# A change to a kernel

A Trainium2 kernel in raw Bass. Each change is traced through the code before it is run; then its result is given, and at the end why.

## The inputs

From the reference program:

~~~python
kernel_name = 'mk_flamingo_gated_d1_seqx_r8_ed53b6'
~~~

The reference program's inputs, by name, type and shape:

~~~text
x: float32 [32, 64, 256]
ctx_2048: float32 [32, 64, 256]
mask_BxS2_bk0: bool [32, 64]
g_xattn: float32 [1]
g_ffn: float32 [1]
L0_ffn_gate_w: float32 [16, 256]
L0_ffn_w1: float32 [16, 352, 256]
L0_ffn_w2: float32 [16, 256, 176]
L0_ffn_shared_w1: float32 [704, 256]
L0_ffn_shared_w2: float32 [256, 352]
~~~

## The kernel

This version passes the check below. Parts that the changes do not touch are left out, as marked.

~~~python
from contextlib import ExitStack
import concourse.bass as bass
from concourse import mybir
B, S, M, D = 32, 64, 64, 256
P = 128
N = B * S
T = N // P
BT = P // S
KC = D // P
G = 4
NGRP = T // G
GT = G * P
E, I, TOPK = 16, 176, 6
IC = 2
IR = I // IC
SI = 352
SC = -(-SI // P)
W1C = KC * 2 * I
ROW = D + E
U = 8
R = 4
ST = (TOPK * N + E * (P - 1)) // P
SW = -(-ST // U) * U
EPS = 1e-5
MASKED = -1e30 * D ** 0.5
AHEAD = 3
C_IDENT, C_IOTA, C_TRI, C_K128, C_ID1, C_PAD, C_END = 0, 128, 256, 384, 400, 416, 417
RAW2 = 3
LATE2 = 6
BY_POOL2 = (0, 1, 2, 3)
HOT = 4
def srows(c):
    return min(P, SI - c * P)
def sparse_block(nc, x, ctx_n, ctx_t, mask, gates, gate_w, w1, w1s, w2, w2s, consts, sel, out):
    f32, f32r, f16 = mybir.dt.float32, mybir.dt.float32r, mybir.dt.float16
    u8, i32, u32 = mybir.dt.uint8, mybir.dt.int32, mybir.dt.uint32
    ALU, ACT, AX = mybir.AluOpType, mybir.ActivationFunctionType, mybir.AxisListType
    rows_dram = nc.dram_tensor("rows_dram", (N + P, ROW), f32, kind="Internal").ap()
    sums = [nc.dram_tensor(f"sum_{k}", (N + P, D), f32, kind="Internal").ap() for k in "xy"]
    with ExitStack() as stack:
        def sem(name):
            return stack.enter_context(nc.semaphore(name))
        def allocator(s):
            return lambda name, shape, dt=f32: s.enter_context(nc.sbuf_tensor(name, shape, dt))
        sb = allocator(stack)
# ... lines 46 to 50 left out
        y = sb("y", [P, G, D])
        chosen = sb("chosen", [P, T, E], f16)
        slot_ids = sb("slot_ids", [P, SW], u32)
        tile_expert = sb("tile_expert", [1, SW], i32)
        gather_ids, scatter_ids = sb("gather_ids", [P, R], u32), sb("scatter_ids", [P, R], u32)
        iotas, tri = sb("iotas", [P, P, TOPK], f16), sb("tri", [P, P], f16)
        ones, zeros16 = sb("ones", [P, P], f16), sb("zeros16", [P, (T + 1) * E], f16)
        tiles_of, expert_of = sb("tiles_of", [P, E]), sb("expert_of", [P, 2])
        prefix = sb("prefix", [P, 2, 8 + E])
        wide = sb("wide", [P, 2, T * E])
        base = sb("base", [P, 2, E])
        places = sb("places", [P, T, 8])
        place_bits = sb("place_bits", [P, 3, T * 8], i32)
        tile_no, slot_no = sb("tile_no", [P, T, 8], f16), sb("slot_no", [P, T, 8], f16)
        first = ExitStack()
        sb = allocator(first)
        RAWC = max(W1C, SC * D)
        raw = sb("raw", [P, 4, RAWC])
        ctx_in, ctxT_in = sb("ctx_in", [P, G, D]), sb("ctxT_in", [P, G, KC, P])
        xn, xnT = sb("xn", [P, G, D]), sb("xnT", [P, G, KC, P])
        probs, probsT = sb("probs", [P, G, P]), sb("probsT", [P, G, P])
        W1sh, W1sl = sb("W1sh", [P, KC, 2 * SI], f32r), sb("W1sl", [P, KC, 2 * SI], f32r)
        W2sh, W2sl = sb("W2sh", [P, SC, D], f32r), sb("W2sl", [P, SC, D], f32r)
        gate_parts_r = sb("gate_parts_r", [P, KC, 2, E], f32r)
        Gh, Gl = gate_parts_r[:, :, 0, :], gate_parts_r[:, :, 1, :]
        raw_gate = sb("raw_gate", [P, KC, E])
        mask_words = sb("mask_words", [BT, T, P // 4], i32)
        mask_in = mask_words[:, :, :].bitcast(u8)
        any_valid, selector = sb("any_valid", [BT, T]), sb("selector", [BT, P])
        bias, selector_r = sb("bias", [BT, T, P], f32r), sb("selector_r", [BT, P], f32r)
        valid_gate = sb("valid_gate", [P, T])
        x_in = sb("x_in", [P, 2, G, D])
        stats, moments = sb("stats", [P, 2, G, 6]), sb("moments", [P, 2, G, 2])
        newton, eps, shift = sb("newton", [P, 2, 8, G]), sb("eps", [P, G]), sb("shift", [P, G])
        small = sb("small", [P, 8, G])
        router = sb("router", [P, 3, G, E])
        rsmall = sb("rsmall", [P, 4, G])
        top8 = sb("top8", [P, G, 8])
        act_s = sb("act_s", [P, 2, GT])
        hsh, hsl = sb("hsh", [P, SC, GT], f32r), sb("hsl", [P, SC, GT], f32r)
        zero = sb("zero", [P, ROW])
        first.close()
        HOT_BYTES = 2 * HOT * TOPK * (P + 2 * SW)
        hot = ExitStack()
        sb = allocator(hot)
        hot_slot = sb("hot_slot", [P, HOT, P, TOPK], f16)
        hot_tile01 = sb("hot_tile01", [P, HOT, SW, TOPK], f16)
        hot_tile = sb("hot_tile", [P, HOT, SW, TOPK], f16)
        hot.close()
        later = ExitStack()
        sb = allocator(later)
        gated, hidden = sb("gated", [P, 2, I]), sb("hidden", [P, 2, I])
        hTh, hTl = sb("hTh", [IR, 2, IC, P], f32r), sb("hTl", [IR, 2, IC, P], f32r)
        sb("hot_rest", [P, HOT_BYTES // 4 - 4 * I - 4 * IC * P])
        raw2 = sb("raw2", [IR, RAW2, 2, IC * D])
        W2h, W2l = sb("W2h", [IR, E, IC, D], f32r), sb("W2l", [IR, E, IC, D], f32r)
        later.close()
        last = ExitStack()
        sb = allocator(last)
        part = sb("part", [P, NGRP, 2, G, D])
        last.close()
        bank = stack.enter_context(nc.psum_tensor("bank", [P, 8, 512], f32))
        xnT_ps = bank[:, 0:2, :].rearrange("p b (t c n) -> p (b t) c n", t=2, c=KC)
        read_ps = bank[:, 0:2, :].rearrange("p b (t n) -> p (b t) n", t=2)
        score_ps = bank[:, 2, :].rearrange("p (t n) -> p t n", t=G)
        x2T_ps = [bank[:, b, :].rearrange("p (t c n) -> p t c n", t=2, c=KC) for b in (0, 1)]
        logit_ps, last_logit_ps = (bank[:, b, 0:G * 2 * E].rearrange("p (t q e) -> p t q e", t=G, q=2) for b in (3, 2))
        outs_ps = [bank[:, b, :].rearrange("p (t n) -> p t n", t=2) for b in (3, 6)]
        gate_ps, up_ps = [bank[:, 4, :], bank[:, 6, :]], [bank[:, 5, :], bank[:, 7, :]]
        valid_ps = bank[:, 7, 0:T]
        rank_ps = bank[:, 0, 0:(T + 1) * E].rearrange("p (t e) -> p t e", e=E)
        inverse_ps = bank[:, 1, 0:SW]
        expert_ps = bank[0:1, 2, 0:P]
        gT_ps, gu_ps, hT_ps, y_ps = bank[:, 0:2, :], bank[:, 2:4, :], bank[:, 4:6, :], bank[:, 6:8, :]
        consts_in, x_arrived, ctx_arrived = sem("consts_in"), sem("x_arrived"), sem("ctx_arrived")
        raw_in = [sem(f"raw_in_{k}") for k in range(4)]
        raw2_in = [sem(f"raw2_in_{k}") for k in range(RAW2)]
        x2_stored, rows_stored, weights_stored, pads_stored = (
            sem("x2_stored"), sem("rows_stored"), sem("weights_stored"), sem("pads_stored"))
        shared_stored = [sem("shared_stored_0"), sem("shared_stored_1")]
        gates_made, valid_reduced, valid_spread, valid_made, bias_made, routing_consts, zero_made, gate_parts = (
            sem("gates_made"), sem("valid_reduced"), sem("valid_spread"), sem("valid_made"), sem("bias_made"),
            sem("routing_consts"), sem("zero_made"), sem("gate_parts"))
# ... lines 134 to 137 left out
        high2_made, low2_made = sem("high2_made"), [sem("low2_by_vector"), sem("low2_by_pool")]
# ... lines 139 to 146 left out
        logits_done, logits_shifted, route_exp, weights_made = (
            sem("logits_done"), sem("logits_shifted"), sem("route_exp"), sem("weights_made"))
        s_up_done, s_tanh_made, s_act_made, s_high_made, s_low_made, s_last_low_made = (
            sem("s_up_done"), sem("s_tanh_made"), sem("s_act_made"), sem("s_high_made"), sem("s_low_made"),
            sem("s_last_low_made"))
        s_down_done, s_out_made = sem("s_down_done"), sem("s_out_made")
        ranked, places_made = sem("ranked"), sem("places_made")
# ... lines 154 to 169 left out
        def wait(eng, s, value):
            if not (isinstance(value, int) and value <= 0):
                eng.wait_ge(s, value)
        def groups(eng, body):
            body(0)
            with eng.Fori(1, NGRP - 2) as n:
                body(n)
            body(NGRP - 2, front=False)
        def slot_tiles(eng, step, turn=None):
            turn = turn or (lambda i: None)
            experts = turn(0)
            for k in range(U):
                step(k, k, 0, experts)
            last = ST // U
            with eng.Fori(1, last) as i:
                experts = turn(i)
                for k in range(U):
                    step(i * U + k, k, i, experts)
            experts = turn(last)
            for k in range(ST - last * U + AHEAD):
                step(last * U + k, k, last, experts)
        turns_made = [0]
        def turn_experts(eng, i, before):
            turns_made[0] += 1
            regs = [eng.alloc_register(f"expert_{turns_made[0]}_{q}") for q in range(before + U)]
            eng.load(regs, tile_expert[0:1, bass.ds(i * U - before, len(regs))])
            return {q - before: bass.RuntimeValue.of_register_unchecked(reg, min_val=0, max_val=E - 1)
                    for q, reg in enumerate(regs)}
        def high2(act, q):
            act.wait_ge(raw2_in[q % RAW2], 16 * (q // RAW2 + 1))
            nc.scalar.copy(W2h[:, 2 * q:2 * q + 2, :, :].rearrange("p e c n -> p (e c n)"),
                           raw2[:, q % RAW2, :, :].rearrange("p e n -> p (e n)")).then_inc(high2_made, 1)
        def low2(eng, engine, q):
            eng.wait_ge(high2_made, q + 1)
            at = slice(2 * q, 2 * q + 2)
            engine.tensor_tensor(W2l[:, at, :, :].rearrange("p e c n -> p (e c n)"),
                                 raw2[:, q % RAW2, :, :].rearrange("p e n -> p (e n)"),
                                 W2h[:, at, :, :].bitcast(f32).rearrange("p e c n -> p (e c n)"),
                                 ALU.subtract).then_inc(low2_made[q in BY_POOL2], 1)
        def shared_low(eng, engine, g, c):
            eng.wait_ge(s_high_made, 3 * g + c + 1)
            r = srows(c)
            engine.tensor_tensor(hsl[0:r, c, :], act_s[0:r, c % 2, :], hsh[0:r, c, :].bitcast(f32), ALU.subtract
                                 ).then_inc(s_low_made if c < 2 else s_last_low_made, 1)
        @block.sync
        def _(sp):
            def load_x(g):
                wait(sp, moments_made[0], g)
                wait(sp, x2_stored, (g - 1) * 16)
                wait(sp, x2n_made, g - 1)
                sp.dma_start(x_in[:, g % 2, :, :],
                             x[bass.ds(g * GT, GT), :].rearrange("(t p) d -> p t d", p=P)).then_inc(x_arrived, 16)
            def load_ctx(g):
                wait(sp, readout_done, g)
                sp.dma_start(ctxT_in[:, :, :, :], ctx_t[:, bass.ds(g * G, G), :, :]).then_inc(ctx_arrived, 16)
                sp.dma_start(ctx_in[:, :, :], ctx_n[bass.ds(g * GT, GT), :].rearrange("(t p) d -> p t d", p=P)
                             ).then_inc(ctx_arrived, 16)
            def load_piece(k, src, cols, made):
                wait(sp, low_made, made)
                sp.dma_start(raw[:, k, 0:cols], src).then_inc(raw_in[k], 16)
            def store_x2(g):
                sp.wait_ge(moments_made[1], g + 1)
                sp.dma_start(sums[0][bass.ds(g * GT, GT), :].rearrange("(t p) d -> p t d", p=P),
                             x_in[:, g % 2, :, :]).then_inc(x2_stored, 16)
            def store_x2n(g):
                sp.wait_ge(x2n_made, g + 1)
                sp.dma_start(rows_dram[bass.ds(g * GT, GT), 0:D].rearrange("(t p) d -> p t d", p=P),
                             rows[:, :, 0:D]).then_inc(rows_stored, 16)
            def store_weights(g):
                sp.wait_ge(weights_made, g + 1)
                sp.dma_start(rows_dram[bass.ds(g * GT, GT), D:ROW].rearrange("(t p) d -> p t d", p=P),
                             rows[:, :, D:ROW]).then_inc(weights_stored, 16)
            def store_shared(g, h):
                sp.wait_ge(s_out_made, 2 * g + h + 1)
                sp.dma_start(sums[1][bass.ds(g * GT + h * 2 * P, 2 * P), :].rearrange("(t p) d -> p t d", p=P),
                             y[:, 2 * h:2 * h + 2, :]).then_inc(shared_stored[h], 16)
            def second_weights(pieces):
                sp.wait_ge(moments_made[1], NGRP)
                for q in pieces:
                    if q >= RAW2:
                        before = q - RAW2
                        pool = before in BY_POOL2
                        sp.wait_ge(low2_made[pool], sum((p in BY_POOL2) == pool for p in range(before + 1)))
                    sp.dma_start(raw2[:, q % RAW2, :, :], w2[:, 2 * q:2 * q + 2, :]).then_inc(raw2_in[q % RAW2], 16)
            load_x(0)
            for dst, src in ((const[:, :], consts), (mask_words[:, :, :], mask), (selector[:, :], sel),
# ... lines 256 to 271 left out
            load_x(2)
            load_piece(2, w1[3, :, :], W1C, 3)
            def body(n):
                for k in range(4):
                    sp.wait_ge(low_made, n * 4 + 4 + k)
                    sp.dma_start(raw[:, (3 + k) % 4, 0:W1C], w1[n * 4 + 4 + k, :, :]).then_inc(raw_in[(3 + k) % 4], 16)
                    if k == 1 and n + 2 < NGRP:
                        load_ctx(n + 2)
                store_x2(n + 1)
                store_x2n(n + 1)
                if n + 3 < NGRP:
                    load_x(n + 3)
                store_weights(n)
                store_shared(n, 0)
                store_shared(n, 1)
            for n in range(NGRP - 1):
                body(n)
            second_weights(range(RAW2))
            store_weights(NGRP - 1)
            store_shared(3, 0)
            store_shared(3, 1)
            second_weights(range(RAW2, E // 2))
            for k in range(R):
                sp.wait_ge(scattered[k], 16 * len(range(k, ST, R)))
            for g in range(NGRP):
                for a in range(2):
                    sp.dma_start(part[:, g, a, :, :],
                                 sums[a][g * GT:(g + 1) * GT, :].rearrange("(t p) d -> p t d", p=P)
                                 ).then_inc(parts_in[g], 16)
            for g in range(NGRP):
                sp.wait_ge(summed, g + 1)
                sp.dma_start(out[g * GT:(g + 1) * GT, :].rearrange("(t p) d -> p t d", p=P),
                             part[:, g, 0, :, :]).then_inc(out_stored, 16)
            sp.wait_ge(out_stored, 16 * NGRP)
        @block.tensor
        def _(pe):
            def split_product(dst, lh, ll, rh, rl, start, stop):
                nc.tensor.matmul(dst, lh, rh, start=start, stop=False)
                nc.tensor.matmul(dst, lh, rl, start=False, stop=False)
                return nc.tensor.matmul(dst, ll, rh, start=False, stop=stop)
            def transpose_xn(g):
                pe.wait_ge(xn_made, g + 1)
                wait(pe, moments_made[1], g)
                for t in range(G):
                    for c in range(KC):
                        end = nc.tensor.transpose(xnT_ps[:, t, c, :], xn[:, t, c * P:(c + 1) * P], identity)
                end.then_inc(xnT_done, 1)
# ... lines 319 to 329 left out
            def transpose_probs(g):
                pe.wait_ge(exp_made, g + 1)
                for t in range(G):
                    end = nc.tensor.transpose(score_ps[:, t, :], probs[:, t, :], identity)
                end.then_inc(probsT_done, 1)
            def readout(g):
                pe.wait_ge(probsT_made, g + 1)
                for t in range(G):
                    end = nc.tensor.matmul(read_ps[:, t, :], probsT[:, t, :], ctx_in[:, t, :], start=True, stop=True)
                end.then_inc(readout_done, 1)
            def transpose_x2n(g, h):
                pe.wait_ge(xnT_made, min(g + 2, NGRP) if isinstance(g, int) else g + 2)
                pe.wait_ge(x2n_made, g + 1)
                for t in range(2):
                    for c in range(KC):
                        end = nc.tensor.transpose(x2T_ps[h][:, t, c, :], rows[:, 2 * h + t, c * P:(c + 1) * P], identity)
                end.then_inc(x2T_done, 1)
            def logits(g, into=logit_ps):
                pe.wait_ge(xTl_made, 2 * g + 2)
                if into is logit_ps:
                    wait(pe, s_out_made, 2 * g - 1)
                for t in range(G):
                    for n, (a, c) in enumerate((a, c) for a in (xTh, xTl) for c in range(KC)):
                        end = nc.tensor.matmul(into[:, t, :, :], a[:, c * GT + t * P:c * GT + (t + 1) * P],
                                               gate_parts_r[:, c, :, :], start=n == 0, stop=n == 2 * KC - 1)
                end.then_inc(logits_done, 1)
            def shared_up(g, c, parts=(0, 1)):
                pe.wait_ge(xTl_made, 2 * g + 2)
                if c == 1:
                    wait(pe, s_out_made, 2 * g)
                wait(pe, s_act_made, 3 * g + c - 1)
                r = srows(c)
                for dst, at in [((gate_ps[c % 2], 0), (up_ps[c % 2], SI))[q] for q in parts]:
                    for k in range(KC):
                        a = slice(at + c * P, at + c * P + r)
                        tok = slice(k * GT, (k + 1) * GT)
                        end = split_product(dst[0:r, :], W1sh[:, k, a], W1sl[:, k, a], xTh[:, tok], xTl[:, tok],
                                            k == 0, k == KC - 1)
                if 1 in parts:
                    end.then_inc(s_up_done, 1)
            def shared_down(g, h):
                pe.wait_ge(s_low_made, 2 * g + 2)
                pe.wait_ge(s_last_low_made, g + 1)
                if h == 0:
                    pe.wait_ge(route_exp, g + 1)
                else:
                    pe.wait_ge(s_act_made, 3 * g + 2)
                for t in range(2):
                    for c in range(SC):
                        r, tok = srows(c), slice((2 * h + t) * P, (2 * h + t + 1) * P)
                        end = split_product(outs_ps[h][:, t, :], hsh[0:r, c, tok], hsl[0:r, c, tok],
                                            W2sh[0:r, c, :], W2sl[0:r, c, :], c == 0, c == SC - 1)
                end.then_inc(s_down_done, 1)
            pe.wait_ge(consts_in, 16 * 5)
            transpose_xn(0)
            pe.wait_ge(bias_made, 1)
            pe.wait_ge(gate_parts, 2)
            scores(0)
            pe.wait_ge(valid_reduced, 1)
            nc.tensor.matmul(valid_ps, selector[:, :], any_valid[:, :], start=True, stop=True).then_inc(valid_spread, 1)
            transpose_probs(0)
            readout(0)
            transpose_xn(1)
            pe.wait_ge(valid_made, 1)
            def body(n, front=True):
                logits(n)
                shared_up(n, 0, (0,))
                transpose_probs(n + 1)
                shared_up(n, 0, (1,))
                readout(n + 1)
                shared_up(n, 1)
                shared_up(n, 2)
                if front:
                    transpose_xn(n + 2)
                transpose_x2n(n + 1, 0)
                transpose_x2n(n + 1, 1)
                if front:
                    scores(n + 2)
                if not front:
                    logits(NGRP - 1, last_logit_ps)
                shared_down(n, 0)
                shared_down(n, 1)
            transpose_x2n(0, 0)
            transpose_x2n(0, 1)
            pe.wait_ge(bias_made, 2)
            scores(1)
            pe.wait_ge(low_made, 3)
            groups(pe, body)
            n = NGRP - 1
            pe.wait_ge(routing_consts, 1)
            pe.wait_ge(weights_made, NGRP)
            nc.tensor.matmul(bank[:, 0, 0:(T + 1) * E], ones[:, :], zeros16[:, :], start=True, stop=False)
            nc.tensor.matmul(bank[:, 0, 0:T * E], tri[:, :], chosen[:, :, :].rearrange("p t e -> p (t e)"),
                             start=False, stop=False)
            for t in range(T):
                later_tiles = chosen[:, t:t + 1, :].to_broadcast([P, T - t, E])
                end = nc.tensor.matmul(rank_ps[:, t + 1:T + 1, :], ones[:, :], later_tiles,
                                       start=False, stop=t == T - 1)
            end.then_inc(ranked, 1)
            def use_hot(t):
                if t % 2:
                    pe.wait_ge(hot_made, t + 1)
                else:
                    pe.wait_ge(hot_scaled, t // 2 + 1)
                for r in range(TOPK):
                    end = nc.tensor.matmul(inverse_ps, hot_slot[:, t % HOT, :, r], hot_tile[:, t % HOT, :, r],
                                           start=t == 0 and r == 0, stop=t == T - 1 and r == TOPK - 1)
                end.then_inc(hot_used, 1)
            shared_up(n, 0)
            shared_up(n, 1)
            use_hot(0)
# ... lines 441 to 446 left out
            pe.wait_ge(expert_counted, 1)
            nc.tensor.matmul(expert_ps, expert_of[:, 1:2], identity, start=True, stop=True).then_inc(expert_turned, 1)
            for t in range(6, T):
                use_hot(t)
            def step(j, k, i, experts):
                static = isinstance(j, int)
                def transpose_rows(j1, k1, i1):
                    pe.wait_ge(gathered[k1], i1 * 16 + 16)
                    wait(pe, c_xTl_made, j1 - 1)
                    for c in range(KC):
                        end = nc.tensor.transpose(gT_ps[:, k1 % 2, c * P:(c + 1) * P],
                                                  rows[:, k1 % R, c * P:(c + 1) * P], identity)
                    end.then_inc(c_xT_done, 1)
                if static and j == 0:
                    transpose_rows(0, 0, 0)
                if not static or j + 1 < ST:
                    transpose_rows(j + 1, (k + 1) % R, i * (U // R) + (k + 1) // R)
                if not static or j < ST:
                    e = experts[k]
                    pe.wait_ge(c_xTl_made, j + 1)
                    wait(pe, c_hidden_made, j - 1)
                    for c in range(KC):
                        at = slice((k % 2) * 2 * P + c * P, (k % 2) * 2 * P + (c + 1) * P)
                        end = split_product(gu_ps[:, k % 2, 0:2 * I], xTh[:, at], xTl[:, at],
                                            W1h[:, bass.ds(e, 1), c, :].rearrange("p e n -> p (e n)"),
                                            W1l[:, bass.ds(e, 1), c, :].rearrange("p e n -> p (e n)"),
                                            c == 0, c == KC - 1)
                    end.then_inc(c_up_done, 1)
                if static and j == 1:
                    pe.wait_ge(low2_made[False], E // 2 - len(BY_POOL2))
                    pe.wait_ge(low2_made[True], len(BY_POOL2))
                if (not static) or 1 <= j <= ST:
                    k1 = (k - 1) % R
                    pe.wait_ge(c_hidden_made, j)
                    wait(pe, c_hTl_made, j - 2)
                    for c in range(IC):
                        end = nc.tensor.transpose(hT_ps[0:IR, k1 % 2, c * P:(c + 1) * P],
                                                  hidden[:, k1 % 2, c * IR:(c + 1) * IR], identity)
                    end.then_inc(c_hT_done, 1)
                if (not static) or 2 <= j <= ST + 1:
                    k2 = (k - 2) % R
                    e = experts[k - 2]
                    pe.wait_ge(c_hTl_made, j - 1)
                    wait(pe, c_y_made, j - 3)
                    for c in range(IC):
                        end = split_product(y_ps[:, k2 % 2, 0:D], hTh[:, k2 % 2, c, :], hTl[:, k2 % 2, c, :],
                                            W2h[:, bass.ds(e, 1), c, :].rearrange("p e n -> p (e n)"),
                                            W2l[:, bass.ds(e, 1), c, :].rearrange("p e n -> p (e n)"),
                                            c == 0, c == IC - 1)
                    end.then_inc(c_down_done, 1)
            pe.wait_ge(expert_made, 1)
            pe.wait_ge(ids_made, 1)
            pe.wait_ge(s_out_made, 2 * NGRP)
            slot_tiles(pe, step, lambda i: turn_experts(pe, i, 0 if isinstance(i, int) and i == 0 else R))
        @block.scalar
        def _(act):
            def copy_xnT(g):
                act.wait_ge(xnT_done, g + 1)
                nc.scalar.copy(xnT[:, :, :, :].rearrange("p t c n -> p (t c n)"),
                               bank[:, 0:2, :].rearrange("p b n -> p (b n)")).then_inc(xnT_made, 1)
            def norm_x(g):
                act.wait_ge(shift_made, g)
                for t in range(G):
                    end = nc.scalar.activation(xn[:, t, :], x_in[:, bass.ds(g % 2, 1), t, :].rearrange("p g d -> p (g d)"),
                                               ACT.Identity, bias=shift[:, t:t + 1], scale=newton[:, 0, 7, t:t + 1])
                end.then_inc(xn_made, 1)
            def exp_scores(g):
                act.wait_ge(max_made, g + 1)
                for t in range(G):
                    end = nc.scalar.activation(probs[:, t, :], score_ps[:, t, :], ACT.Exp, bias=small[:, 1, t:t + 1],
                                               scale=D ** -0.5, accum_out=small[:, 2, t:t + 1])
                end.then_inc(exp_made, 1)
            def copy_probsT(g):
                act.wait_ge(probsT_done, g + 1)
                nc.scalar.copy(probsT[:, :, :].rearrange("p t n -> p (t n)"), bank[:, 2, :]).then_inc(probsT_made, 1)
            def high_x2n(g, h):
                act.wait_ge(x2T_done, 2 * g + h + 1)
                nc.scalar.copy(xTh[:, :].rearrange("p (c t n) -> p t c n", c=KC, t=G)[:, 2 * h:2 * h + 2, :, :],
                               x2T_ps[h]).then_inc(xTh_made, 1)
            def exp_logits(g):
                act.wait_ge(logits_shifted, g + 1)
                nc.scalar.activation(router[:, 0, :, :], router[:, 1, :, :], ACT.Exp).then_inc(route_exp, 1)
            def shared_tanh(g, c):
                act.wait_ge(s_up_done, 3 * g + c + 1)
                if c == 0:
                    wait(act, s_last_low_made, g)
                else:
                    wait(act, s_low_made, 2 * g + c - 1)
                r = srows(c)
                nc.scalar.activation(act_s[0:r, c % 2, :], gate_ps[c % 2][0:r, :], ACT.Tanh, scale=0.5
                                     ).then_inc(s_tanh_made, 1)
            def shared_high(g, c):
                act.wait_ge(s_act_made, 3 * g + c + 1)
                if c == 0:
                    wait(act, s_down_done, 2 * g)
                r = srows(c)
                nc.scalar.copy(hsh[0:r, c, :], act_s[0:r, c % 2, :]).then_inc(s_high_made, 1)
            def shared_out(g, h):
                act.wait_ge(s_down_done, 2 * g + h + 1)
                wait(act, shared_stored[h], g * 16)
                nc.scalar.copy(y[:, 2 * h:2 * h + 2, :], outs_ps[h]).then_inc(s_out_made, 1)
            def high(k, dst, cols, value):
                act.wait_ge(raw_in[k], value)
                nc.scalar.copy(dst, raw[:, k, 0:cols]).then_inc(high_made, 1)
            def high_expert(e, k, value):
                high(k, W1h[:, bass.ds(e, 1), :, :].rearrange("p e c n -> p (e c n)"), W1C, value)
            act.wait_ge(consts_in, 16 * 5)
            nc.scalar.activation(gate_tanh[:, :], gates_in[:, :], ACT.Tanh).then_inc(gates_made, 1)
            nc.scalar.copy(Gh, raw_gate[:, :, :])
            nc.scalar.copy(selector_r[:, :], selector[:, :]).then_inc(gate_parts, 1)
            copy_xnT(0)
            high(0, W1sh[:, 0, :], 2 * SI, 16)
# ... lines 559 to 565 left out
            def body(n, front=True):
                def expert(k):
                    high_expert(n * 4 + 4 + k, (3 + k) % 4, n * 16 + (32 if k == 0 else 48))
                exp_logits(n)
                copy_probsT(n + 1)
                shared_tanh(n, 0)
                shared_high(n, 0)
                expert(0)
                if front:
                    norm_x(n + 2)
                shared_tanh(n, 1)
                expert(1)
                shared_tanh(n, 2)
                if front:
                    copy_xnT(n + 2)
                high_x2n(n + 1, 0)
                high_x2n(n + 1, 1)
                shared_high(n, 1)
                shared_high(n, 2)
                expert(2)
                if front:
                    exp_scores(n + 2)
                expert(3)
                shared_out(n, 0)
                shared_out(n, 1)
            high_x2n(0, 0)
            high_x2n(0, 1)
            exp_scores(1)
            for k in range(1, 4):
                high_expert(k, (3 + k) % 4, 32)
            groups(act, body)
            n = NGRP - 1
            def scale_hot(t):
                act.wait_ge(hot_made, t + 1)
                if t >= HOT:
                    act.wait_ge(hot_used, t - HOT + 1)
                nc.scalar.activation(hot_tile[:, t % HOT, :, :], hot_tile01[:, t % HOT, :, :], ACT.Copy,
                                     scale=const[:, C_ID1 + t:C_ID1 + t + 1]).then_inc(hot_scaled, 1)
            exp_logits(n)
            shared_tanh(n, 0)
            shared_high(n, 0)
            scale_hot(0)
            shared_tanh(n, 1)
            shared_high(n, 1)
            scale_hot(2)
            scale_hot(4)
            shared_tanh(n, 2)
            shared_high(n, 2)
            scale_hot(6)
            shared_out(n, 0)
            shared_out(n, 1)
            act.wait_ge(expert_turned, 1)
            nc.scalar.copy(tile_expert[:, :], expert_ps[:, 0:SW]).then_inc(expert_made, 1)
            for t in range(8, T, 2):
                scale_hot(t)
                high2(act, t // 2 - 4)
            for q in range(T // 2 - 4, LATE2):
                high2(act, q)
            def step(j, k, i, experts):
                static = isinstance(j, int)
                def high_rows(j1, k1):
                    act.wait_ge(c_xT_done, j1 + 1)
                    nc.scalar.copy(xTh[:, (k1 % 2) * 2 * P:(k1 % 2 + 1) * 2 * P], gT_ps[:, k1 % 2, 0:2 * P]
                                   ).then_inc(c_xTh_made, 1)
                if static and j == 0:
                    high_rows(0, 0)
                if not static or j + 1 < ST:
                    high_rows(j + 1, k + 1)
                if static and j == 0:
                    for q in range(LATE2, E // 2):
                        high2(act, q)
                if not static or j < ST:
                    act.wait_ge(c_up_done, j + 1)
                    nc.scalar.activation(gated[:, k % 2, :], gu_ps[:, k % 2, 0:I], ACT.Tanh, scale=0.5
                                         ).then_inc(c_tanh_made, 1)
                if (not static) or 1 <= j <= ST:
                    act.wait_ge(c_hT_done, j)
                    nc.scalar.copy(hTh[:, (k - 1) % 2, :, :], hT_ps[0:IR, (k - 1) % 2, 0:IC * P].rearrange(
                        "p (c n) -> p c n", c=IC)).then_inc(c_hTh_made, 1)
                if (not static) or 2 <= j <= ST + 1:
                    k2 = (k - 2) % R
                    act.wait_ge(c_down_done, j - 1)
                    wait(act, scattered[k2], (i * (U // R) + (k - 2) // R) * 16)
                    nc.scalar.copy(y[:, k2, :], y_ps[:, k2 % 2, 0:D]).then_inc(c_y_made, 1)
            act.wait_ge(shared_stored[0], 16 * NGRP)
            act.wait_ge(shared_stored[1], 16 * NGRP)
            slot_tiles(act, step)
        @block.vector
        def _(dve):
            def chained(ins, value):
                ins.then_inc(vector_step, 1)
                dve.wait_ge(vector_step, value)
            def chain_over():
                dve.sem_clear(vector_step)
            def x_tile(g, t):
                return x_in[:, bass.ds(g % 2, 1), t, :].rearrange("p g d -> p (g d)")
# ... lines 662 to 695 left out
            def norm_x(g):
                norm(g, 0, xn).then_inc(xn_made, 1)
            def score_max(g):
                dve.wait_ge(scored, g + 1)
                chained(nc.vector.tensor_reduce(out=small[:, 0, :], in_=score_ps, axis=AX.X, op=ALU.max), 1)
                nc.vector.tensor_scalar(small[:, 1, :], small[:, 0, :], -(D ** -0.5), None, ALU.mult
                                        ).then_inc(max_made, 1)
                chain_over()
# ... lines 704 to 715 left out
            def norm_x2(g):
                wait(dve, rows_stored, g * 16)
                norm(g, 1, rows).then_inc(x2n_made, 1)
# ... lines 719 to 726 left out
            def route(g, logit_ps=logit_ps):
# ... lines 728 to 750 left out
                nc.vector.scalar_tensor_tensor(out=rows[:, :, D:ROW], in0=router[:, 1, :, :], scalar=half_tanh[:, :],
                                               in1=now, op0=ALU.mult, op1=ALU.mult).then_inc(weights_made, 1)
                chain_over()
            def shared_act(g, c):
# ... lines 755 to 775 left out
            def ids(ring, j1, k1, made):
                nc.vector.tensor_copy(ring[:, k1:k1 + 1], slot_ids[:, bass.ds(j1, 1)]).then_inc(made, 1)
            dve.wait_ge(x_arrived, 16)
            moments_of(0, 0)
            rstd_here(0, 0)
            norm_x(0)
            def make_bias(tiles):
                nc.vector.tensor_scalar(bias[:, tiles, :], mask_in[:, tiles, :], 1.0, -MASKED, ALU.subtract, ALU.mult
                                        ).then_inc(bias_made, 1)
            dve.wait_ge(consts_in, 16 * 5)
            make_bias(slice(0, G))
            nc.vector.tensor_reduce(out=any_valid[:, :], in_=mask_in, axis=AX.X, op=ALU.max).then_inc(valid_reduced, 1)
            dve.wait_ge(gate_parts, 1)
            nc.vector.tensor_tensor(Gl, raw_gate[:, :, :], Gh.bitcast(f32), ALU.subtract
# ... lines 790 to 804 left out
            nc.vector.memset(prefix[:, :, :], 0.0)
            nc.vector.memset(zeros16[:, :], 0.0).then_inc(routing_consts, 1)
            attend(0)
            moments_of(1, 0)
            rstd_here(0, 1)
            norm_x2(0)
            def body(n, front=True):
                if front:
                    dve.wait_ge(x_arrived, n * 16 + 48)
                    dve.sem_inc(x_seen, 1)
                    moments_of(0, n + 2)
                route(n)
                shared_act(n, 0)
                attend(n + 1)
                moments_of(1, n + 1)
                rstd_here(n + 1, 1)
                norm_x2(n + 1)
                shared_act(n, 1)
                shared_act(n, 2)
                low_x2n(n + 1, 0)
                low_x2n(n + 1, 1)
                shared_low(dve, nc.vector, n, 2)
                if front:
                    score_max(n + 2)
# ... lines 829 to 833 left out
            route(n, last_logit_ps)
            dve.wait_ge(ranked, 1)
            over = wide[:, 0, :].rearrange("p (e k) -> p e k", e=E)
            chained(nc.vector.tensor_tensor(over, rank_ps[:, T, :].unsqueeze(2).to_broadcast([P, E, T]),
# ... lines 838 to 893 left out
            def step(j, k, i, experts):
                static = isinstance(j, int)
                def low_rows(j1, k1):
                    dve.wait_ge(c_xTh_made, j1 + 1)
                    at = slice((k1 % 2) * 2 * P, (k1 % 2 + 1) * 2 * P)
                    nc.vector.tensor_tensor(xTl[:, at], gT_ps[:, k1 % 2, 0:2 * P], xTh[:, at].bitcast(f32),
                                            ALU.subtract).then_inc(c_xTl_made, 1)
                if static and j == 0:
                    low_rows(0, 0)
                if not static or j + 1 < ST:
                    low_rows(j + 1, k + 1)
                if static and j == 0:
                    for q in range(LATE2, E // 2):
                        low2(dve, nc.vector, q)
                if not static or j < ST:
                    dve.wait_ge(c_tanh_made, j + 1)
                    e = experts[k]
                    g = gated[:, k % 2, :]
                    nc.vector.scalar_tensor_tensor(out=g, in0=g, scalar=1.0, in1=gu_ps[:, k % 2, 0:I],
                                                   op0=ALU.add, op1=ALU.mult).then_inc(c_gated_made, 1)
                    dve.wait_ge(c_gated_made, j + 1)
                    nc.vector.scalar_tensor_tensor(out=hidden[:, k % 2, :], in0=g, scalar=rows[:, k % R, bass.ds(e + D, 1)],
                                                   in1=gu_ps[:, k % 2, I:2 * I], op0=ALU.mult, op1=ALU.mult
                                                   ).then_inc(c_hidden_made, 1)
                if not static or j + R < ST:
                    ids(gather_ids, j + R, k % R, gather_ids_made)
                if (not static) or 2 <= j <= ST + 1:
                    wait(dve, scattered[(k - 2) % R], (i * (U // R) + (k - 2) // R) * 16)
                if (not static) or 1 <= j <= ST:
                    k1 = (k - 1) % 2
                    dve.wait_ge(c_hTh_made, j)
                    nc.vector.tensor_tensor(hTl[:, k1, :, :], hT_ps[0:IR, k1, 0:IC * P].rearrange("p (c n) -> p c n", c=IC),
                                            hTh[:, k1, :, :].bitcast(f32), ALU.subtract).then_inc(c_hTl_made, 1)
                if (not static) or 2 <= j <= ST + 1:
                    k2 = (k - 2) % R
                    ids(scatter_ids, j - 2, k2, scatter_ids_made)
# ... lines 930 to 935 left out
        def _(pool):
            def rstd(g):
                n = newton[:, 0, :, :]
                step = [0]
                def chained(ins):
                    step[0] += 1
                    ins.then_inc(pool_step, 1)
                    pool.wait_ge(pool_step, step[0])
                pool.wait_ge(moments_made[0], g + 1)
                chained(nc.gpsimd.tensor_tensor(n[:, 0, :], moments[:, 0, :, 1], eps[:, :], ALU.add))
                nc.gpsimd.tensor_scalar(n[:, 1, :], n[:, 0, :], -0.5, None, ALU.mult)
# ... lines 947 to 954 left out
                chained(nc.gpsimd.tensor_tensor(n[:, 3, :], n[:, 7, :], moments[:, 0, :, 0], ALU.mult))
                nc.gpsimd.tensor_scalar(shift[:, :], n[:, 3, :], -1.0, None, ALU.mult).then_inc(shift_made, 1)
                pool.sem_clear(pool_step)
            def low(dst, k, high, cols, value):
                pool.wait_ge(high_made, value)
                nc.gpsimd.tensor_tensor(dst, raw[:, k, 0:cols], high, ALU.subtract).then_inc(low_made, 1)
            def low_expert(e, k, value):
                low(W1l[:, bass.ds(e, 1), :, :].rearrange("p e c n -> p (e c n)"), k,
                    W1h[:, bass.ds(e, 1), :, :].bitcast(f32).rearrange("p e c n -> p (e c n)"), W1C, value)
            nc.gpsimd.memset(eps[:, :], EPS).then_inc(pool_step, 1)
            pool.wait_ge(pool_step, 1)
            pool.sem_clear(pool_step)
            rstd(1)
            for k in range(2):
                low(W1sl[:, k, :], k, W1sh[:, k, :].bitcast(f32), 2 * SI, k + 1)
            low(W2sl[:, :, :].rearrange("p c n -> p (c n)"), 2, W2sh[:, :, :].bitcast(f32).rearrange("p c n -> p (c n)"),
                SC * D, 3)
            for k in range(4):
                low_expert(k, (3 + k) % 4, 4 + k)
            def body(n, front=True):
                def expert(k):
                    low_expert(n * 4 + 4 + k, (3 + k) % 4, n * 4 + 8 + k)
                if front:
                    rstd(n + 2)
                shared_low(pool, nc.gpsimd, n, 0)
                expert(0)
                expert(1)
                shared_low(pool, nc.gpsimd, n, 1)
                expert(2)
                expert(3)
            groups(pool, body)
            for c in range(2):
                shared_low(pool, nc.gpsimd, NGRP - 1, c)
            for q in BY_POOL2:
                low2(pool, nc.gpsimd, q)
            def no_wait_in_dma():
                pool.sem_inc(dma_allowed, 1)
            def gather(j, k):
                pool.wait_ge(gather_ids_made, j + 1)
                no_wait_in_dma()
                nc.gpsimd.indirect_dma_start(
                    out=rows[:, k, :], out_offset=None, in_=rows_dram,
                    in_offset=bass.IndirectOffsetOnAxis(ap=gather_ids[:, k:k + 1], axis=0),
                    bounds_check=N + P - 1).then_inc(gathered[k], 16)
            def step(j, k, i, experts):
                static = isinstance(j, int)
                if static and j == 0:
                    for q in range(AHEAD):
                        gather(q, q)
                if not static or j + AHEAD < ST:
                    wait(pool, c_hidden_made, j)
                    gather(j + AHEAD, (k + AHEAD) % R)
                if not static or j >= 3:
                    k3 = (k - 3) % R
                    wait(pool, scattered[(k - 5) % R], (i * (U // R) + (k - 5) // R + 1) * 16)
                    pool.wait_ge(scatter_ids_made, j - 2)
                    pool.wait_ge(c_y_made, j - 2)
                    no_wait_in_dma()
                    nc.gpsimd.indirect_dma_start(
                        out=sums[k3 % 2], out_offset=bass.IndirectOffsetOnAxis(ap=scatter_ids[:, k3:k3 + 1], axis=0),
                        in_=y[:, k3, :], in_offset=None, bounds_check=N + P - 1,
                        compute_op=ALU.add).then_inc(scattered[k3], 16)
            pool.wait_ge(ids_made, 1)
            pool.wait_ge(pads_stored, 16 * 3)
            pool.wait_ge(rows_stored, 16 * NGRP)
            pool.wait_ge(weights_stored, 16 * NGRP)
            pool.wait_ge(x2_stored, 16 * NGRP)
            for h in range(2):
                pool.wait_ge(shared_stored[h], 16 * NGRP)
            slot_tiles(pool, step)
def kernel(x, ctx_2048, mask_BxS2_bk0, g_xattn, g_ffn, L0_ffn_gate_w, L0_ffn_w1, L0_ffn_w2,
           L0_ffn_shared_w1, L0_ffn_shared_w2):
    import numpy as np
    import concourse.bacc as bacc
    from concourse.bass_utils import run_bass_kernel_spmd
    c, f = np.ascontiguousarray, np.float32
    x, ctx = np.asarray(x).reshape(N, D), np.asarray(ctx_2048).reshape(N, D)
    ctx_t = c(ctx.reshape(T, P, KC, P).transpose(3, 0, 2, 1))
    mask = np.zeros((BT, T, P), np.uint8)
    bits = np.asarray(mask_BxS2_bk0).view(np.uint8).reshape(T, BT, M)
    for b in range(BT):
        mask[b, :, b * M:(b + 1) * M] = bits[:, b, :]
    mask = mask.view(np.int32)
# ... lines 1038 to 1056 left out
    args = {k: nc.dram_tensor("in_" + k, a.shape, mybir.dt.from_np(a.dtype), kind="ExternalInput").ap()
            for k, a in arrays.items()}
    out = nc.dram_tensor("out", (N, D), mybir.dt.float32, kind="ExternalOutput").ap()
# ... lines 1060 to 1063 left out
~~~

## The check

Each version is built for the chip and then run in the instruction-level simulator with its race detector on. The run must end, and the outputs must be finite and agree with the reference within bounds. A version can fail by a data race, a semaphore race, a deadlock, NaN or inf, wrong values, a read of memory that it has not written, or a refusal by the build. The simulator fills memory that was never written with NaN and refuses most reads of bytes that still belong to an earlier tile.

## Change 1, to the kernel above

~~~diff
--- before.py
+++ after.py
@@ -26,8 +26,8 @@
 AHEAD = 3
 C_IDENT, C_IOTA, C_TRI, C_K128, C_ID1, C_PAD, C_END = 0, 128, 256, 384, 400, 416, 417
 RAW2 = 3
-LATE2 = 6
-BY_POOL2 = (0, 1, 2, 3)
+LATE2 = 7
+BY_POOL2 = (0, 1, 2, 3, 4)
 HOT = 4
 def srows(c):
     return min(P, SI - c * P)
@@ -281,12 +281,13 @@
                 store_x2n(n + 1)
                 if n + 3 < NGRP:
                     load_x(n + 3)
+                if n + 2 == NGRP:
+                    second_weights(range(RAW2))
                 store_weights(n)
                 store_shared(n, 0)
                 store_shared(n, 1)
             for n in range(NGRP - 1):
                 body(n)
-            second_weights(range(RAW2))
             store_weights(NGRP - 1)
             store_shared(3, 0)
             store_shared(3, 1)
@@ -391,6 +392,17 @@
             readout(0)
             transpose_xn(1)
             pe.wait_ge(valid_made, 1)
+            def rank():
+                pe.wait_ge(routing_consts, 1)
+                pe.wait_ge(weights_made, NGRP)
+                nc.tensor.matmul(bank[:, 0, 0:(T + 1) * E], ones[:, :], zeros16[:, :], start=True, stop=False)
+                nc.tensor.matmul(bank[:, 0, 0:T * E], tri[:, :], chosen[:, :, :].rearrange("p t e -> p (t e)"),
+                                 start=False, stop=False)
+                for t in range(T):
+                    later_tiles = chosen[:, t:t + 1, :].to_broadcast([P, T - t, E])
+                    end = nc.tensor.matmul(rank_ps[:, t + 1:T + 1, :], ones[:, :], later_tiles,
+                                           start=False, stop=t == T - 1)
+                end.then_inc(ranked, 1)
             def body(n, front=True):
                 logits(n)
                 shared_up(n, 0, (0,))
@@ -408,6 +420,8 @@
                 if not front:
                     logits(NGRP - 1, last_logit_ps)
                 shared_down(n, 0)
+                if not front:
+                    rank()
                 shared_down(n, 1)
             transpose_x2n(0, 0)
             transpose_x2n(0, 1)
@@ -416,16 +430,6 @@
             pe.wait_ge(low_made, 3)
             groups(pe, body)
             n = NGRP - 1
-            pe.wait_ge(routing_consts, 1)
-            pe.wait_ge(weights_made, NGRP)
-            nc.tensor.matmul(bank[:, 0, 0:(T + 1) * E], ones[:, :], zeros16[:, :], start=True, stop=False)
-            nc.tensor.matmul(bank[:, 0, 0:T * E], tri[:, :], chosen[:, :, :].rearrange("p t e -> p (t e)"),
-                             start=False, stop=False)
-            for t in range(T):
-                later_tiles = chosen[:, t:t + 1, :].to_broadcast([P, T - t, E])
-                end = nc.tensor.matmul(rank_ps[:, t + 1:T + 1, :], ones[:, :], later_tiles,
-                                       start=False, stop=t == T - 1)
-            end.then_inc(ranked, 1)
             def use_hot(t):
                 if t % 2:
                     pe.wait_ge(hot_made, t + 1)
@@ -586,8 +590,14 @@
                 if front:
                     exp_scores(n + 2)
                 expert(3)
+                if not front:
+                    exp_logits(NGRP - 1)
+                    high2(act, 0)
+                    high2(act, 1)
                 shared_out(n, 0)
                 shared_out(n, 1)
+                if not front:
+                    high2(act, 2)
             high_x2n(0, 0)
             high_x2n(0, 1)
             exp_scores(1)
@@ -601,9 +611,9 @@
                     act.wait_ge(hot_used, t - HOT + 1)
                 nc.scalar.activation(hot_tile[:, t % HOT, :, :], hot_tile01[:, t % HOT, :, :], ACT.Copy,
                                      scale=const[:, C_ID1 + t:C_ID1 + t + 1]).then_inc(hot_scaled, 1)
-            exp_logits(n)
             shared_tanh(n, 0)
             shared_high(n, 0)
+            high2(act, 3)
             scale_hot(0)
             shared_tanh(n, 1)
             shared_high(n, 1)
@@ -618,8 +628,9 @@
             nc.scalar.copy(tile_expert[:, :], expert_ps[:, 0:SW]).then_inc(expert_made, 1)
             for t in range(8, T, 2):
                 scale_hot(t)
-                high2(act, t // 2 - 4)
-            for q in range(T // 2 - 4, LATE2):
+                if t in (8, 12):
+                    high2(act, t // 4 + 2)
+            for q in range(6, LATE2):
                 high2(act, q)
             def step(j, k, i, experts):
                 static = isinstance(j, int)
@@ -983,10 +994,11 @@
                 expert(2)
                 expert(3)
             groups(pool, body)
-            for c in range(2):
-                shared_low(pool, nc.gpsimd, NGRP - 1, c)
+            pool.wait_ge(x2_stored, 16 * NGRP)
             for q in BY_POOL2:
                 low2(pool, nc.gpsimd, q)
+                if q >= len(BY_POOL2) - 3 and q < len(BY_POOL2) - 1:
+                    shared_low(pool, nc.gpsimd, NGRP - 1, q - len(BY_POOL2) + 3)
             def no_wait_in_dma():
                 pool.sem_inc(dma_allowed, 1)
             def gather(j, k):
@@ -1018,7 +1030,6 @@
             pool.wait_ge(pads_stored, 16 * 3)
             pool.wait_ge(rows_stored, 16 * NGRP)
             pool.wait_ge(weights_stored, 16 * NGRP)
-            pool.wait_ge(x2_stored, 16 * NGRP)
             for h in range(2):
                 pool.wait_ge(shared_stored[h], 16 * NGRP)
             slot_tiles(pool, step)
~~~

### Trace

1. Hunks in order.
 - Constants: `LATE2` goes 6 to 7; `BY_POOL2` gains 4.
 - SP: `second_weights(range(RAW2))` moves into trip n=2, before `store_weights(2)`. It touches raw2 slots 0 to 2 and `raw2_in`.
 - PE: the rank block becomes `rank()` (bank 0, `ranked`), called between `shared_down(2, 0)` and `shared_down(2, 1)`.
 - ACT body, last trip: `exp_logits(3)`, `high2(0)` and `high2(1)` come before the `shared_out(2, ·)` pair, and `high2(2)` after it.
 - ACT tail: `exp_logits(n)` is removed, `high2(act, 3)` is put before `scale_hot(0)`, and `high2` 4 and 5 run at t=8 and t=12, then 6.
 - Pool: the `x2_stored` wait moves before low2, and `shared_low(3, 0)` and `shared_low(3, 1)` are interleaved with low2.

2. Counts of the weight pieces. ACT order is q=0,1,2,3, then t=8 gives 8//4+2=4, t=12 gives 5, then `range(6, 7)` gives 6, and `range(LATE2, E // 2)` gives 7. Each q appears once and in order, so `high2_made >= q + 1` counts correctly. Pool makes low parts 0 to 4. Vector's step makes 7; the lines for 5 and 6 are left out. PE waits for 8−5=3 and 5. The counts close on the printed constants, subject to those left-out lines.

3. Rank moved. Does bank 0 still hold data someone needs? `rank()` waits `weights_made >= 4`, which route(3) increments on Vector after body(2), hence after `low_x2n(3, ·)`. The ACT copy of x2T for group 3 precedes `exp_logits(3)`, whose result route(3) needs. `logits(3, last_logit_ps)` uses bank 2 and is issued before `shared_down(2, 0)`, so rank's wait can be met: route(3) needs logits and `exp_logits(3)`, and ACT reaches the latter before any `shared_out(2, ·)`. Parts of route are left out, but no printed wait makes a cycle here. `shared_down(2, 0)` needs `route_exp >= 3`, which is met earlier.

4. Where does W2h lie? SW: ST=(6·2048+16·127)//128=111, so SW=112. HOT_BYTES=2·4·6·(128+224)=16896.
 In `later`: gated and hidden 2816, hTh and hTl 4096, hot_rest 9984, together 16896. raw2 is 3·2·512·4=12288, so it covers 16896 to 29184. W2h starts at 29184 and each q takes 2·512·4=4096. W2l starts at 61952.
 In `first`, from the same base: raw 12288, ctx_in, ctxT_in, xn and xnT 4096 each, probs and probsT 2048 each. The total is 32768, so W1sh covers 32768 to 38400 and W1sl 38400 to 44032. W2sh follows to 47104.
 After W2sl (50176) come gate parts 256, raw_gate 128, mask 2048, any_valid 64, selector 512, bias 8192, selector_r 512 and valid_gate 64. x_in therefore starts at 61952, the start of W2l, which agrees with the added wait on `x2_stored` before low2.

5. Question: does an early high2 write live bytes? `high2(act, 0)` writes W2h at 29184 to 33280 on IR=88 partitions. Its last 512 bytes are 32768 to 33280, which is `W1sh[0:88, 0, 0:128]`. `high2(act, 1)` writes 33280 to 37376, and `high2(act, 2)` writes 37376 to 41472, all inside W1sh and W1sl.
 PE still has `shared_up(n, 0)` with n=3, issued after `groups(pe, body)`. For c=0, k=0 it reads `W1sh[:, 0, 0:128]` as lhsT, the same bytes. Before the change, all high2 calls stood after `shared_out(n, 1)` of group 3, which waits `s_down_done >= 8`, so those reads had ended.

6. Does anything order the two? `high2(act, 0)` waits only `raw2_in[0] >= 16`; on its own queue it follows `exp_logits(3)`. That chain covers PE up to `logits(3)`, not `shared_up(3, 0)`. In the other direction, `shared_up(3, 0)` waits `xTl_made >= 8` and `s_act_made >= 8`, and PE's queue had `weights_made >= 4` in rank; none of these follows high2(0). The wait on `s_out_made` in `shared_up` applies to c==1 only.
 So an ACT write and PE reads of the same SBUF bytes are unordered. The skill's architecture page says the engines run in parallel and synchronise only through semaphores, and that unsynced access to the same memory is a hazard. For c=1, `s_out_made >= 6` places the read after high2(0) and high2(1), so on a chip it takes overwritten weights: an ordered wrong value.

7. Pool's low2(2) as well: W2l for q=2 is 70144 to 74240. After x_in: stats 192, moments 64, newton 256, eps and shift 32, small 128, router 768, rsmall 64 and top8 128 end at 71776, up to padding of the small tiles. act_s then runs to about 75872, so low2(2) covers `act_s[:, 0]`. It waits `high2_made >= 3`, which comes just before `shared_tanh(3, 0)` on ACT writes `act_s[0:r, 0, :]`. Nothing printed orders these two, and `shared_low(3, 0)` reads the buffer after low2(2) on Pool. A second race.

8. SP against ACT at q=3. `high2(act, 3)` waits `raw2_in[0] >= 16 * (3 // 3 + 1)` = 32. The second load of slot 0 is q=3 in `second_weights(range(RAW2, E // 2))`, which SP issues after `store_shared(3, 0)` and `store_shared(3, 1)`. Those wait `s_out_made >= 7` and 8. Their increments come from `shared_out(3, ·)` on ACT, behind `high2(act, 3)` in the same queue.
 The cycle is ACT high2(3), SP store_shared(3), ACT shared_out(3). It would hang on every schedule if the run got that far.

9. Which comes first? ACT reaches high2(3) only after `shared_tanh(3, 0)`, which waits `s_up_done >= 10`, i.e. after `shared_up(3, 0)` has completed. High2(0) also precedes it on ACT. So both sides of the unordered pair in step 6 have run before the cycle in step 8 can stop anything.

10. SP's moved loads: `second_weights` waits `moments_made[1] >= 4`, as before. Slots 0 to 2 lie over ctxT_in, xn, xnT and the first 512 bytes of probs. Part of attend is left out, so nothing more is claimed about them.

11. Weighing. The W2h pieces over W1sh are written while group 3's shared up-projection is pending, with no semaphore between; that is met first. The act_s overlap is a second race. The wait for the q=3 load is a certain deadlock, but later. On a chip, wrong values would follow from the c=1 read. The forecast is a data race reported before the hang.

Verdict before the run: it fails with a data race (chance of passing: 2 in 100).

### Result

The version failed with a data race.

~~~text
RaceCondition: Single-core race (core 0)
READ(W1sh) without proper synchronization with prior op WRITE(W2h) which is Activation instruction #93, but this READ is only synchronized with Activation instructions through #92.
Prior Instruction I-2464 : ACT TensorCopy wait:S[raw2_in_0]>=16 out=[dt.float32r@W2h_set:[[8192, 88], [1, 1024]]] in=[dt.float32@raw2_set:[[3072, 88], [1, 1024]]]  update:S[high2_made]++1
Current Instruction I-742 :  PE Matmult wait:S[s_act_made]>=8 out=[dt.float32@bank_set+2048:[[4096, 128], [1, 512]]] in=[dt.float32r@xTh_set:[[1024, 128], [1, 512]], dt.float32r@W1sh_set:[[1408, 128], [1, 128]]] start_tensor_calc=True stop_tensor_calc=False tile_size=(128, 128) tile_position=(0, 0) 
~~~

## Trying a fix

Steps 5 and 6 found this fault: instruction #93, I-2464, is `high2(act, 0)` writing W2h; I-742 is `shared_up(3, 0)` reading W1sh, synchronised only through #92. Dead bytes must lie under early pieces. Steps 7 and 8, and likely `zero` under `low2(6)`, need ordering too.

~~~diff
--- before.py
+++ after.py
@@ -70,6 +70,4 @@
         xn, xnT = sb("xn", [P, G, D]), sb("xnT", [P, G, KC, P])
         probs, probsT = sb("probs", [P, G, P]), sb("probsT", [P, G, P])
-        W1sh, W1sl = sb("W1sh", [P, KC, 2 * SI], f32r), sb("W1sl", [P, KC, 2 * SI], f32r)
-        W2sh, W2sl = sb("W2sh", [P, SC, D], f32r), sb("W2sl", [P, SC, D], f32r)
         gate_parts_r = sb("gate_parts_r", [P, KC, 2, E], f32r)
         Gh, Gl = gate_parts_r[:, :, 0, :], gate_parts_r[:, :, 1, :]
@@ -80,4 +78,6 @@
         bias, selector_r = sb("bias", [BT, T, P], f32r), sb("selector_r", [BT, P], f32r)
         valid_gate = sb("valid_gate", [P, T])
+        W1sh, W1sl = sb("W1sh", [P, KC, 2 * SI], f32r), sb("W1sl", [P, KC, 2 * SI], f32r)
+        W2sh, W2sl = sb("W2sh", [P, SC, D], f32r), sb("W2sl", [P, SC, D], f32r)
         x_in = sb("x_in", [P, 2, G, D])
         stats, moments = sb("stats", [P, 2, G, 6]), sb("moments", [P, 2, G, 2])
@@ -614,5 +614,4 @@
             shared_tanh(n, 0)
             shared_high(n, 0)
-            high2(act, 3)
             scale_hot(0)
             shared_tanh(n, 1)
@@ -629,6 +628,7 @@
             for t in range(8, T, 2):
                 scale_hot(t)
-                if t in (8, 12):
-                    high2(act, t // 4 + 2)
+                if t < 14:
+                    high2(act, t // 2 - 1)
+            act.wait_ge(pads_stored, 16 * 3)
             for q in range(6, LATE2):
                 high2(act, q)
@@ -997,7 +997,9 @@
             pool.wait_ge(x2_stored, 16 * NGRP)
             for q in BY_POOL2:
+                if q == 2:
+                    pool.wait_ge(expert_made, 1)
                 low2(pool, nc.gpsimd, q)
-                if q >= len(BY_POOL2) - 3 and q < len(BY_POOL2) - 1:
-                    shared_low(pool, nc.gpsimd, NGRP - 1, q - len(BY_POOL2) + 3)
+                if q < 2:
+                    shared_low(pool, nc.gpsimd, NGRP - 1, q)
             def no_wait_in_dma():
                 pool.sem_inc(dma_allowed, 1)
~~~

W1sh now starts at 44544, so `high2` 0 to 2, ending at 41472, cover only finished attention and gate buffers. x_in stays at 61952. Piece 3 is copied after `shared_out(3, 1)`, which breaks the cycle, and `low2` 2 to 4 wait for `expert_made`. The counts stay 5 and 3. The wait on `pads_stored` protects `zero`. The remaining risk is a scratch use in left-out Vector lines, or the moved raw2 loads; success is more likely than not. Chance of passing: 77 in 100.

The patched version passed the check.

The run confirms that the patched version passes; it was not run on a chip. The layout swap cures the fault. Given up are the early `high2(act, 3)` and the interleaving of `low2` 2 to 4. "Dead bytes must lie under early pieces" is too strong: a wait after the last read would also do. `expert_made` may order more than needed, and the `pads_stored` wait guesses at left-out lines; no run tested either alone. That the attention and gate buffers under `high2` 0 to 2, and the buffers under the moved raw2 loads, are finished rests partly on left-out lines of `scores`, `attend` and `route`.

## Why change 1 failed

Bytes shared by two allocations may be overwritten once a chain of semaphores and queue order places the write after the last use, read or write, of the old contents. The chain through `exp_logits(3)` ends at `logits(3)` on PE. Before the change, each `high2` stood after `shared_out(n, 1)`, whose `s_down_done >= 8` follows every read of the shared weights.

A chip is harmed: engines order through semaphores (the Trainium skill's architecture page), and `shared_up(3, 1)` would multiply overwritten weights (not run).

The trace in hindsight. The forecast before the run was right. Steps 4 to 6 decided it, and their offsets hold when recounted. Step 3 rests partly on the left-out `route`, step 2 on unseen low2 calls for pieces 5 and 6.

The message settles step 6. It shows neither step 7's `act_s` race nor step 8's cycle; both follow from the code, and no run showed them. The patched version removes both: `low2` of piece 2 waits for `expert_made`, which ACT raises after `shared_out(3, 1)`, and `high2(act, 3)` now comes after that copy too, so `store_shared(3, 0)` and `store_shared(3, 1)` can be issued first.

To carry over. When a write into a buffer laid over an earlier allocation is moved ahead, add up both layouts in bytes per piece and check that semaphores, together with queue order, place each piece after the last use, read or write, of the old bytes.
